# Two layers of cross-attention and quantised feed-forward over 32 sequences

A Trainium2 kernel in raw Bass, and a series of changes to it. Each change is traced through the code, then its result is given.

All 32 sequences stay in the SBUF tensor `x`, and four blocks run on it: `layer0_attention`, `layer0_ffn`, `layer1_attention` and `layer1_ffn`. The attention blocks walk 16 pairs of sequences with two pairs before a hardware loop and two after it; the feed-forward blocks walk 8 turns of four sequences. In each block the vector engine takes normalisation statistics, gpsimd raises `var` to the power -0.5, the tensor engine multiplies and transposes into PSUM banks, and the scalar engine evacuates banks; in every block but `layer0_ffn` it also applies `Exp` or `Silu`. Counting semaphores with thresholds in the pair, sequence or turn number order the engines. Within one engine the `Steps` helper counts completed instructions, and `leave` asserts that a loop body recorded exactly the steps given to `enter`.

## The inputs

The reference program's inputs, by name, type and shape:

~~~text
x: float32 [32, 128, 128]
ctx_1024: float32 [32, 77, 128]
mask_BxSxS2_ik0: int32 [32, 128, 77]
mask_1x1xSxS2_ik0: int32 [1, 1, 128, 77]
L0_xattn_Wq: float32 [128, 1024]
L0_xattn_Wk: float32 [128, 1024]
L0_xattn_Wv: float32 [128, 1024]
L0_xattn_Wo: float32 [1024, 128]
L0_ffn_kernel: float32 [128, 128]
L0_ffn_bias: float32 [128]
L0_ffn_a: float32 [128, 16]
L0_ffn_b: float32 [16, 128]
L1_xattn_Wq_w: float32 [128, 128]
L1_xattn_Wq_b: float32 [128]
L1_xattn_Wk_w: float32 [128, 128]
L1_xattn_Wk_b: float32 [128]
L1_xattn_Wv_w: float32 [128, 128]
L1_xattn_Wv_b: float32 [128]
L1_xattn_Wo_w: float32 [128, 128]
L1_xattn_Wo_b: float32 [128]
L1_ffn_w_gate: float32 [512, 128]
L1_ffn_w_up: float32 [512, 128]
L1_ffn_w_down: float32 [128, 512]
~~~

## The kernel

This version passes the check below. Parts that the changes do not touch are left out, as marked.

~~~python
from contextlib import ExitStack
import numpy as np
import concourse.bass as bass
from concourse import mybir
ALU = mybir.AluOpType
ACT = mybir.ActivationFunctionType
F32 = mybir.dt.float32
BF16 = mybir.dt.bfloat16
I32 = mybir.dt.int32
AX = mybir.AxisListType.X
R_ADD = bass.bass_isa.ReduceOp.add
R_MAX = bass.bass_isa.ReduceOp.max
B, S, D, KL = 32, 128, 128, 77
PAIRS = B // 2
H0, DK0 = 16, 64
H1, DK1 = 16, 8
TILES = H0 * DK0 // 128
FF = 512
EPS = 1e-5
MASKED = -float(2 ** 30)
MAGIC = 1.5 * 2.0 ** 23
CROW = 96
FOLD = CROW + H0
KP = 80
KM, KR = 64, 13
RPAD = 16
def constants():
    import ml_dtypes
    bf = ml_dtypes.bfloat16
    inv = (1.0 / 10000.0 ** (np.arange(0, DK0, 2, dtype=np.float32) / DK0)).astype(np.float32)
    ang = np.arange(S, dtype=np.float32)[None, :] * inv[(np.arange(128) % DK0) // 2][:, None]
    cos, sin = np.cos(ang).astype(np.float32), np.sin(ang).astype(np.float32)
    sin[0::2] *= -1
    rope = np.stack([cos / 8, sin / 8, cos, sin], 1).astype(np.float32)
    fold0 = np.zeros((FOLD, H0, KL), np.float32)
    for h in range(H0):
        fold0[np.arange(KL), h, np.arange(KL)] = 1
        fold0[CROW + h, h, :] = -1
    sel = np.zeros((80, TILES, 128), np.float32)
    for t in range(TILES):
        for part in range(3):
            for e in range(2):
                sel[32 * part + 8 * (t // 4) + 4 * e + t % 4, t, 64 * e:64 * e + 64] = 1
    fold1 = np.zeros((FOLD, 10, 128), np.float32)
    for h in range(H1):
        t, o = h // 2, 64 * (h % 2)
        fold1[np.arange(KM), t, o + np.arange(KM)] = 1
        fold1[CROW + h, t, o:o + KM] = -1
        t, o = 8 + h // 8, RPAD * (h % 8)
        fold1[KM + np.arange(KR), t, o + np.arange(KR)] = 1
        fold1[CROW + h, t, o:o + KR] = -1
    rows = np.arange(128)
    blk = (rows[:, None] // DK1 == np.arange(H1)[None, :]).astype(np.float32)
    half = (rows[:, None] // 64 == np.arange(2)[None, :]).astype(np.float32)
    eighth = ((rows[:, None] // RPAD == np.arange(8)[None, :]) & (rows[:, None] % RPAD < KR)).astype(np.float32)
    return {
        "c_rope": rope, "c_id": np.eye(128, dtype=np.float32), "c_idb": np.eye(128).astype(bf),
        "c_fold0": fold0.astype(bf), "c_sel": sel.astype(bf), "c_fold1": fold1.astype(bf),
        "c_blocks": np.concatenate([blk, half, eighth], 1),
    }
class Steps:
    def __init__(self, engine, sem):
        self.engine, self.sem, self.n, self.base = engine, sem, 0, 0
    def did(self, instruction):
        self.n += 1
        return instruction.then_inc(self.sem, 1)
    def wait(self):
        self.engine.wait_ge(self.sem, self.base + self.n)
    def link(self, instruction):
        self.did(instruction)
        self.wait()
    def enter(self, i, first, per):
        self.before, self.per = self.n, per
        self.base, self.n = i * per + (self.before - first * per), 0
    def leave(self, turns):
        assert self.n == self.per, (self.n, self.per)
        self.base, self.n = 0, self.before + self.per * turns
def layer0_attention(nc, ctx, t):
    sb = lambda name, shape, dt: ctx.enter_context(nc.sbuf_tensor("a0_" + name, shape, dt))
    sem = lambda name: ctx.enter_context(nc.semaphore("a0_" + name))
    x = t["x"]
    wq, wk, wv = (sb(n, [128, 1024], F32) for n in ("wq", "wk", "wv"))
    wo = sb("wo", [128, TILES, D], F32)
    rope = sb("rope", [128, 4, S], F32)
    fold_w = sb("fold_w", [FOLD, H0, KL], BF16)
    sel = sb("sel", [80, TILES, 128], BF16)
    ctx_in = [sb(f"ctx_in{i}", [KL, 2, D], F32) for i in range(2)]
    mask_in = [sb(f"mask_in{i}", [S, 2, KL], I32) for i in range(2)]
    am = [sb(f"am{i}", [S, 2, FOLD], BF16) for i in range(2)]
# ... lines 90 to 108 left out
    st6 = sb("st6", [S, 2, 6], F32)
    mv = sb("mv", [S, 2, 2], F32)
    kept = sb("kept", [S, 2], F32)
    var = sb("var", [S, 2], F32)
    rstd = sb("rstd", [S, 2], F32)
    scale = sb("scale", [S, 2], F32)
# ... lines 115 to 118 left out
    setup = sem("setup")
    stats_ready, rstd_ready, xhat_ready = sem("stats_ready"), sem("rstd_ready"), sem("xhat_ready")
    a_full, a_free = [sem(f"a_full{i}") for i in range(2)], [sem(f"a_free{i}") for i in range(2)]
    s_full, s_free = [sem(f"s_full{i}") for i in range(3)], [sem(f"s_free{i}") for i in range(3)]
# ... lines 123 to 127 left out
    ROPES = 7
    SM_BANK = (ps[1], ps[2], ps[0], pm)
    SM_FULL, SM_FREE = (s_full[1], s_full[2], s_full[0], m_full), (s_free[1], s_free[2], s_free[0], last_maxima)
    SM_COUNT = (lambda b: 2 * b, lambda b: 2 * b, lambda b: 3 * b, lambda b: 2 * b)
    ST_BANK = (0, 1, 2, 0)
    ST_COUNT = (lambda b: 3 * b + 1, lambda b: 2 * b + 1, lambda b: 2 * b + 1, lambda b: 3 * b + 2)
    SM_HEADS = ((0, 2, 4, 6, 8, 10), (1, 3, 5, 7, 9, 11), (12, 14), (13, 15))
    ST_HEADS = ((0, 2, 4, 6), (1, 3, 5, 7), (8, 10, 12, 14), (9, 11, 13, 15))
    PV_COUNT = (lambda b: 3 * b, lambda b: 4 * b, lambda b: 3 * b + 1, lambda b: 4 * b + 1)
    R_COUNT = (lambda b: 3 * b + 2, lambda b: 4 * b + 2)
    OUT_COUNT = lambda b: 4 * b + 3
    def pairs_loop(engine, slot, steps=None, per=0):
        for p in (0, 1):
            slot(2 * p, p, p % 2, 0, True)
            slot(2 * p + 1, p, p % 2, 1, True)
        with engine.Fori(1, PAIRS // 2 - 1) as i:
            if steps:
                steps.enter(i, 1, per)
            for half in range(2):
                p = 2 * i + half
                for j in range(2):
                    slot(4 * i + 2 * half + j, p, half, j, True)
        if steps:
            steps.leave(PAIRS // 2 - 2)
        for p in (PAIRS - 2, PAIRS - 1):
            for j in range(2):
                slot(2 * p + j, p, p % 2, j, p < PAIRS - 1)
    block = ctx.enter_context(nc.Block())
    @block.sync
    def _(sp):
        for dst, src in ((wq, t["Wq0"]), (wk, t["Wk0"]), (wv, t["Wv0"]), (rope, t["c_rope"])):
            sp.dma_start(dst[:], src).then_inc(weights_in, 16)
        sp.dma_start(wo[:], t["Wo0"].rearrange("(t p) n -> p t n", p=128)).then_inc(weights_in, 16)
        sp.dma_start(fold_w[:], t["c_fold0"]).then_inc(weights_in, 16)
        sp.dma_start(sel[:], t["c_sel"]).then_inc(weights_in, 16)
        def sums_turn(b):
            sp.wait_ge(o_free[1], PV_COUNT[3](b) + 1)
            sp.dma_start(sums[:], sum_row[DK0:DK0 + 1, :, :]).then_inc(sums_in, 16)
        def load(p, P):
            sp.dma_start(ctx_in[P][:], t["ctx"][bass.ds(2 * p, 2)].rearrange("b k d -> k b d")).then_inc(inputs_in[P], 16)
            sp.dma_start(mask_in[P][:], t["mask0"][bass.ds(2 * p, 2)].rearrange("b s k -> s b k")).then_inc(inputs_in[P], 16)
        def slot(b, p, P, j, more):
            if j == 0 and more:
                load_next(p, P)
            sums_turn(b)
        def load_next(p, P):
            if isinstance(p, int) and p + 2 >= PAIRS:
                return
            sp.wait_ge(a_free[0], a_count(p, 0) + 1)
            load(p + 2, P)
        load(0, 0)
        load(1, 1)
        pairs_loop(sp, slot)
    @block.gpsimd
    def _(pool):
        steps = Steps(pool, pool_step)
        for i in range(2):
            nc.gpsimd.memset(am[i][:, :, KL:CROW], 0.0).then_inc(setup, 1)
            nc.gpsimd.memset(vs[i][:, :, :, DK0:DK0 + 1], 1.0).then_inc(setup, 1)
        nc.gpsimd.memset(rec_parts[:], 0.0).then_inc(setup, 1)
        nc.gpsimd.memset(t["minus_half"][:], -0.5).then_inc(setup, 1)
        pool.wait_ge(setup, 6)
        pool.wait_ge(weights_in, 7 * 16)
        def pre(p):
            pool.wait_ge(stats_ready, p + 1)
            nc.gpsimd.tensor_tensor(rstd[:], var[:], t["minus_half"][:, 0:2], ALU.pow).then_inc(rstd_ready, 1)
        def rope_turn(p, P, k):
            pool.wait_ge(a_free[(k + 1) % 2], a_count(p, k + 1) + 1)
            if k < 4:
                n, (a, c) = 4, (S, 2 * S)
                out = qr[P][:, 2 * k:2 * k + 2, :, :].rearrange("p t j s -> p (t j) s")
                table = rope[:, 1:2, :].broadcast_to([128, n, S])
                width = S
            else:
                lo, hi = 3 * (k - 4), min(3 * (k - 4) + 3, TILES)
                n = 2 * (hi - lo)
                out = kr[P][:, lo:hi, :, :].rearrange("p t j s -> p (t j) s")
                table = rope[:, 3:4, 0:KL].broadcast_to([128, n, KL])
                width = KL
            tv = turned[k % 2][:, 0:n * width].rearrange("p (n s) -> p n s", s=width)
            sv = straight[k % 2][:, 0:n * width].rearrange("p (n s) -> p n s", s=width)
            steps.link(nc.gpsimd.tensor_tensor(tv, tv, table, ALU.mult))
            nc.gpsimd.tensor_tensor(out, sv, tv, ALU.add).then_inc(roped, 1)
        pre(0)
        for k in range(7):
            rope_turn(0, 0, k)
        def slot(b, p, P, j, more):
            if j == 0 and more:
                pre(p + 1)
                for k in range(7):
                    rope_turn(p + 1, 1 - P, k)
        pairs_loop(pool, slot, steps, 14)
    @block.vector
    def _(dve):
        steps = Steps(dve, dve_step)
        def pre(p, P):
            dve.wait_ge(inputs_in[P], 32 * (p // 2) + 32 if isinstance(p, int) else (p - P) * 16 + 32)
            steps.link(nc.vector.tensor_scalar(am[P][:, :, 0:KL], mask_in[P][:], 0.0, MASKED, ALU.is_equal, ALU.mult))
            steps.did(nc.vector.tensor_reduce(kept[:], am[P][:, :, 0:KL], AX, ALU.max))
            for j in range(2):
                steps.did(nc.vector.bn_stats(st6[:, j, :], x[:, 2 * p + j, :]))
            steps.wait()
            steps.did(nc.vector.memset(var[:], EPS))
            for j in range(2):
                steps.did(nc.vector.bn_aggr(mv[:, j, :], st6[:, j, :]))
            steps.wait()
            nc.vector.tensor_tensor(var[:], mv[:, :, 1], var[:], ALU.add).then_inc(stats_ready, 1)
            steps.link(nc.vector.tensor_scalar(kept[:], kept[:], -1.0, None, ALU.is_ge))
            dve.wait_ge(rstd_ready, p + 1)
            steps.link(nc.vector.tensor_tensor(scale[:], rstd[:], kept[:], ALU.mult))
            for j in range(2):
                last = nc.vector.tensor_scalar(xhat[:, j, :], x[:, 2 * p + j, :], mv[:, j, 0:1], scale[:, j:j + 1],
                                               ALU.subtract, ALU.mult)
                if j == 0:
                    steps.did(last)
            last.then_inc(xhat_ready, 1)
# ... lines 244 to 256 left out
        def maxima(b, P, j, m):
            dve.wait_ge(SM_FULL[m], SM_COUNT[m](b) + 1)
            n, first = len(SM_HEADS[m]), CROW + SM_HEADS[m][0]
            nc.vector.tensor_reduce(am[P][:, j, first:first + 2 * n - 1:2],
                                    SM_BANK[m][:, 0:n * KL].rearrange("p (h k) -> p h k", k=KL),
                                    AX, ALU.max).then_inc(SM_FREE[m], 1)
# ... lines 263 to 270 left out
        def normalise(b):
            for r in range(2):
                dve.wait_ge(o_full[r], R_COUNT[r](b) + 1)
                nc.vector.tensor_tensor(oTn[:, 4 * r:4 * r + 4, :], po[r][:].rearrange("p (t s) -> p t s", s=S),
                                        oT[:, 4 * r:4 * r + 4, :], ALU.mult).then_inc(o_free[r], 1)
        def residual(b):
            dve.wait_ge(o_full[1], OUT_COUNT(b) + 1)
            nc.vector.tensor_tensor(x[:, b, :], po[1][:, 0:D], x[:, b, :], ALU.add).then_inc(o_free[1], 1)
        dve.wait_ge(t["x_in"], t["x_in_all"])
        dve.wait_ge(setup, 6)
# ... lines 281 to 284 left out
        for m in range(4):
            maxima(0, 0, 0, m)
        def slot(b, p, P, j, more):
            if j == 0:
                if more:
# ... lines 290 to 299 left out
                        rope_turn(p + 1, 1 - P, k)
                residual(b)
            else:
                if more:
                    for m in range(4):
                        maxima(b + 1, 1 - P, 0, m)
                reciprocals(b)
                normalise(b)
                residual(b)
        pairs_loop(dve, slot, steps, 54)
    @block.scalar
    def _(act):
        def transposed(p, P):
            act.wait_ge(a_full[0], a_count(p, 0) + 1)
            nc.scalar.copy(xT[:], pa[0][:, 0:2 * S])
            nc.scalar.copy(ctxT[:], pa[0][:, 2 * S:2 * S + 2 * KL]).then_inc(a_free[0], 1)
        def values_in(p, P, v):
            act.wait_ge(a_full[v % 2], a_count(p, 8 + v) + 1)
            nc.scalar.copy(vs[P][:, v // 2, 8 * (v % 2):8 * (v % 2) + 8, 0:DK0],
# ... lines 319 to 349 left out
        fold_in(0)
        def slot(b, p, P, j, more):
            exps(b)
            if j == 0:
# ... lines 354 to 370 left out
    def _(pe):
# ... lines 372 to 460 left out
        turn_maxima(0, 0, 0)
        def slot(b, p, P, j, more):
            scores(b, P, j)
            if j == 0:
# ... lines 465 to 493 left out
def layer0_ffn(nc, ctx, t):
    sb = lambda name, shape, dt: ctx.enter_context(nc.sbuf_tensor("f0_" + name, shape, dt))
    sem = lambda name: ctx.enter_context(nc.semaphore("f0_" + name))
    x, bank = t["x"], t["bank"]
    G = 4
    TURNS = B // G
# ... lines 500 to 508 left out
    lora_turned, lora_sbuf, lora_done, w_ready = (sem(n) for n in ("lora_turned", "lora_sbuf", "lora_done", "w_ready"))
    stats_ready, rstd_ready, xhat_ready, bias_added = (sem(n) for n in ("stats_ready", "rstd_ready", "xhat_ready", "bias_added"))
    turned, xT_ready, product, added = (sem(n) for n in ("turned", "xT_ready", "product", "added"))
    pT, pY, pL = bank[0], bank[1:3], bank[3]
    block = ctx.enter_context(nc.Block())
    @block.sync
    def _(sp):
        sp.dma_start(w[:], t["Wf0"]).then_inc(weights_in, 16)
        sp.dma_start(lora_a[:], t["la"]).then_inc(weights_in, 16)
        sp.dma_start(lora_b[:], t["lb"]).then_inc(weights_in, 16)
        sp.dma_start(bias[:, 0, :], t["bf0"].rearrange("(a d) -> a d", a=1).broadcast_to([S, D])).then_inc(weights_in, 16)
    @block.gpsimd
    def _(pool):
        pool.wait_ge(row_max, 1)
        nc.gpsimd.partition_all_reduce(wstep[:, 0:1], wmax[:], 128, R_MAX).then_inc(step_max, 1)
        def turn(g):
            pool.wait_ge(stats_ready, g + 1)
            nc.gpsimd.tensor_tensor(rstd[:], var[:], t["minus_half"][:, 0:G], ALU.pow).then_inc(rstd_ready, 1)
            pool.wait_ge(xhat_ready, g + 1)
            rows = x[:, bass.ds(G * g, G), :]
            nc.gpsimd.tensor_tensor(rows, rows, bias[:].broadcast_to([S, G, D]), ALU.add).then_inc(bias_added, 1)
        with pool.Fori(0, TURNS) as g:
            turn(g)
    @block.vector
    def _(dve):
        steps = Steps(dve, dve_step)
        dve.wait_ge(weights_in, 64)
        nc.vector.tensor_reduce(wmax[:], w[:], AX, ALU.max, apply_absolute_value=True).then_inc(row_max, 1)
        dve.wait_ge(step_max, 1)
        steps.link(nc.vector.tensor_scalar(wstep[:, 1:2], wstep[:, 0:1], 1.0 / 7.0, None, ALU.mult))
        steps.link(nc.vector.reciprocal(winv[:], wstep[:, 1:2]))
        steps.link(nc.vector.tensor_scalar(w[:], w[:], winv[:, 0:1], MAGIC, ALU.mult, ALU.add))
        steps.link(nc.vector.tensor_scalar(w[:], w[:], MAGIC, 7.0, ALU.subtract, ALU.min))
        steps.link(nc.vector.tensor_scalar(w[:], w[:], -8.0, wstep[:, 1:2], ALU.max, ALU.mult))
        dve.wait_ge(lora_turned, 1)
        nc.vector.tensor_copy(lora_aT[:], pL[0:16, 0:D]).then_inc(lora_sbuf, 1)
        dve.wait_ge(lora_done, 1)
        nc.vector.tensor_tensor(w[:], pL[:, D:2 * D], w[:], ALU.add).then_inc(w_ready, 1)
        def normalise(g):
            for j in range(G):
                steps.did(nc.vector.bn_stats(st6[:, j, :], x[:, G * g + j, :]))
            steps.wait()
            steps.did(nc.vector.memset(var[:], EPS))
            for j in range(G):
                steps.did(nc.vector.bn_aggr(mv[:, j, :], st6[:, j, :]))
            steps.wait()
            nc.vector.tensor_tensor(var[:], mv[:, :, 1], var[:], ALU.add).then_inc(stats_ready, 1)
            dve.wait_ge(rstd_ready, g + 1)
            dve.wait_ge(turned, g)
            for j in range(G):
                last = nc.vector.tensor_scalar(xhat[:, j, :], x[:, G * g + j, :], mv[:, j, 0:1], rstd[:, j:j + 1],
                                               ALU.subtract, ALU.mult)
                if j < G - 1:
                    steps.did(last)
            last.then_inc(xhat_ready, 1)
        def residual(g, bk):
            dve.wait_ge(product, g + 1)
            dve.wait_ge(bias_added, g + 1)
            rows = x[:, bass.ds(G * g, G), :]
            nc.vector.tensor_tensor(rows, pY[bk][:].rearrange("p (j d) -> p j d", d=D), rows, ALU.add).then_inc(added, 1)
        normalise(0)
        with dve.Fori(0, TURNS // 2 - 1) as i:
            steps.enter(i, 0, 24)
            for half in range(2):
                normalise(2 * i + half + 1)
                residual(2 * i + half, half)
            steps.leave(TURNS // 2 - 1)
        normalise(TURNS - 1)
        residual(TURNS - 2, 0)
        residual(TURNS - 1, 1)
    @block.scalar
    def _(act):
        def turn(g):
            act.wait_ge(turned, g + 1)
            act.wait_ge(product, g)
            nc.scalar.copy(xT[:], pT[:].rearrange("p (j s) -> p j s", s=S)).then_inc(xT_ready, 1)
        with act.Fori(0, TURNS) as g:
            turn(g)
    @block.tensor
    def _(pe):
        pe.wait_ge(weights_in, 64)
        nc.tensor.transpose(pL[0:16, 0:D], lora_a[:], t["ident"][:]).then_inc(lora_turned, 1)
        pe.wait_ge(lora_sbuf, 1)
        nc.tensor.matmul(pL[:, D:2 * D], lora_aT[:], lora_b[:], start=True, stop=True).then_inc(lora_done, 1)
        pe.wait_ge(w_ready, 1)
        def turn(g, bk):
            pe.wait_ge(xhat_ready, g + 1)
            pe.wait_ge(xT_ready, g)
            for j in range(G):
                last = nc.tensor.transpose(pT[:, j * S:(j + 1) * S], xhat[:, j, :], t["ident"][:])
            last.then_inc(turned, 1)
            pe.wait_ge(xT_ready, g + 1)
            if bk == 0:
                pe.wait_ge(added, g)
            for j in range(G):
                last = nc.tensor.matmul(pY[bk][:, j * D:(j + 1) * D], xT[:, j, :], w[:], start=True, stop=True)
            last.then_inc(product, 1)
        with pe.Fori(0, TURNS // 2) as i:
            turn(2 * i, 0)
            turn(2 * i + 1, 1)
def layer1_attention(nc, ctx, t):
    sb = lambda name, shape, dt: ctx.enter_context(nc.sbuf_tensor("a1_" + name, shape, dt))
    sem = lambda name: ctx.enter_context(nc.semaphore("a1_" + name))
    x, bank = t["x"], t["bank"]
    wq, wk, wv, wo = (sb(n, [D, D], F32) for n in ("wq", "wk", "wv", "wo"))
    bq, bk = sb("bq", [D, 1], F32), sb("bk", [D, 1], F32)
    bv, bo = sb("bv", [S, 1, D], F32), sb("bo", [S, 1, D], F32)
# ... lines 616 to 622 left out
    ctx_in = [sb(f"ctx_in{i}", [KL, 2, D], F32) for i in range(2)]
    st6, mv = sb("st6", [S, 2, 6], F32), sb("mv", [S, 2, 2], F32)
    var, rstd = sb("var", [S, 2], F32), sb("rstd", [S, 2], F32)
    xhat = sb("xhat", [S, 2, D], F32)
    xT, ctxT = sb("xT", [D, 2 * S], F32), sb("ctxT", [D, 2 * KL], F32)
# ... lines 628 to 644 left out
    setup, masks_ready, mask_turned, kept_turned, fold_set = (
        sem(n) for n in ("setup", "masks_ready", "mask_turned", "kept_turned", "fold_set"))
    stats_ready, rstd_ready, xhat_ready, bias_added = (sem(n) for n in ("stats_ready", "rstd_ready", "xhat_ready", "bias_added"))
    a_full, a_free = [sem(f"a_full{i}") for i in range(2)], [sem(f"a_free{i}") for i in range(2)]
    s_full, s_free = [sem(f"s_full{i}") for i in range(3)], [sem(f"s_free{i}") for i in range(3)]
# ... lines 650 to 655 left out
    WEIGHTS = 16 * 12
    BLK, HALF, EIGHTH = (blocks[:, 0:16], blocks[:, 16:18], blocks[:, 18:26])
    def pairs_loop(engine, slot, steps=None, per=0):
        for p in (0, 1):
            for j in range(2):
                slot(2 * p + j, p, p % 2, j, True)
        with engine.Fori(1, PAIRS // 2 - 1) as i:
            if steps:
                steps.enter(i, 1, per)
            for half in range(2):
                for j in range(2):
                    slot(4 * i + 2 * half + j, 2 * i + half, half, j, True)
        if steps:
            steps.leave(PAIRS // 2 - 2)
        for p in (PAIRS - 2, PAIRS - 1):
            for j in range(2):
                slot(2 * p + j, p, p % 2, j, p < PAIRS - 1)
    block = ctx.enter_context(nc.Block())
    @block.sync
    def _(sp):
        for dst, src in ((mask[:], t["mask1"][0, 0]), (blocks[:], t["c_blocks"]), (fold_w[:], t["c_fold1"]),
                         (wq[:], t["Wq1"]), (wk[:], t["Wk1"]), (wv[:], t["Wv1"]), (wo[:], t["Wo1"]),
                         (bq[:], t["bq1"].rearrange("(d a) -> d a", a=1)), (bk[:], t["bk1"].rearrange("(d a) -> d a", a=1)),
                         (bv[:, 0, :], t["bv1"].rearrange("(a d) -> a d", a=1).broadcast_to([S, D])),
                         (bo[:, 0, :], t["bo1"].rearrange("(a d) -> a d", a=1).broadcast_to([S, D])),
                         (ampad[0:1, 0:1], t["c_idb"][0:1, 0:1])):
            sp.dma_start(dst, src).then_inc(weights_in, 16)
        def load(p, P):
            sp.dma_start(ctx_in[P][:], t["ctx"][bass.ds(2 * p, 2)].rearrange("b k d -> k b d")).then_inc(inputs_in[P], 16)
        def slot(b, p, P, j, more):
            if j == 0 and more and not (isinstance(p, int) and p + 2 >= PAIRS):
                sp.wait_ge(a_free[0], 2 * p + 1)
                load(p + 2, P)
        load(0, 0)
        load(1, 1)
        pairs_loop(sp, slot)
    @block.gpsimd
    def _(pool):
# ... lines 694 to 705 left out
        def pre(p):
            pool.wait_ge(stats_ready, p + 1)
            nc.gpsimd.tensor_tensor(rstd[:], var[:], t["minus_half"][:, 0:2], ALU.pow).then_inc(rstd_ready, 1)
            pool.wait_ge(xhat_ready, p + 1)
            rows = x[:, bass.ds(2 * p, 2), :]
            nc.gpsimd.tensor_tensor(rows, rows, bo[:].broadcast_to([S, 2, D]), ALU.add).then_inc(bias_added, 1)
        def spread_keys(p, P):
            pool.wait_ge(qk_ready, p + 1)
# ... lines 714 to 737 left out
        spread_values(0, 0)
        def slot(b, p, P, j, more):
            if j == 0 and more:
                pre(p + 1)
                spread_keys(p + 1, 1 - P)
                spread_values(p + 1, 1 - P)
        pairs_loop(pool, slot, steps, 8)
    @block.vector
    def _(dve):
# ... lines 747 to 753 left out
        steps.link(nc.vector.tensor_scalar(kept[:], kept[:], -1.0, float(np.float32(1) / np.sqrt(np.float32(DK1))),
                                           ALU.is_ge, ALU.mult))
        nc.vector.tensor_scalar(kept_row[:], t["ident"][:], 0.0, kept[:, 0:1], ALU.mult, ALU.add).then_inc(masks_ready, 1)
        dve.wait_ge(mask_turned, 1)
        steps.did(nc.vector.tensor_copy(fold[:], pm[:].bitcast(BF16)[0:FOLD, 0:S]))
        dve.wait_ge(kept_turned, 1)
        nc.vector.tensor_copy(kept_all[:], pa[0][:, 0:2 * S].rearrange("p (j s) -> p j s", s=S)).then_inc(fold_set, 1)
        steps.wait()
        def pre(p, P):
            for j in range(2):
                steps.did(nc.vector.bn_stats(st6[:, j, :], x[:, 2 * p + j, :]))
            steps.wait()
            steps.did(nc.vector.memset(var[:], EPS))
            for j in range(2):
                steps.did(nc.vector.bn_aggr(mv[:, j, :], st6[:, j, :]))
            steps.wait()
            nc.vector.tensor_tensor(var[:], mv[:, :, 1], var[:], ALU.add).then_inc(stats_ready, 1)
            dve.wait_ge(rstd_ready, p + 1)
            dve.wait_ge(a_free[0], 2 * p)
            for j in range(2):
                last = nc.vector.tensor_scalar(xhat[:, j, :], x[:, 2 * p + j, :], mv[:, j, 0:1], rstd[:, j:j + 1],
                                               ALU.subtract, ALU.mult)
                if j == 0:
                    steps.did(last)
            last.then_inc(xhat_ready, 1)
        def queries_keys(p, P):
            dve.wait_ge(a_full[1], p + 1)
            dve.wait_ge(keys_ready, 2 * p)
            nc.vector.tensor_scalar(k1[:], pa[1][:, 2 * S:2 * S + 2 * KL].rearrange("p (j k) -> p j k", k=KL),
                                    bk[:, 0:1], None, ALU.add).then_inc(qk_ready, 1)
            nc.vector.scalar_tensor_tensor(q1[P][:], pa[1][:, 0:2 * S].rearrange("p (j s) -> p j s", s=S), bq[:, 0:1],
                                           kept_all[:], ALU.add, ALU.mult).then_inc(a_free[1], 1)
        def values_in(p, P):
            dve.wait_ge(a_full[0], 2 * p + 2)
            dve.wait_ge(vals_ready, 2 * p)
            steps.did(nc.vector.tensor_tensor(vtmp[:].rearrange("p j m d -> p (j m) d"),
                                              pa[0][:].rearrange("p (n d) -> p n d", d=D),
                                              bv[:].broadcast_to([128, 4, D]), ALU.add))
            steps.wait()
            nc.vector.nop().then_inc(vals_in, 1)
# ... lines 794 to 802 left out
        def normalise(b):
            dve.wait_ge(o_full[0], b + 1)
            pv = po[0][:, 0:H1 * (DK1 + 1)].rearrange("p (h d) -> p h d", d=DK1 + 1)
            steps.link(nc.vector.reciprocal(rec[:], pv[:, :, DK1:]))
            nc.vector.tensor_tensor(out_n[:], pv[:, :, 0:DK1], rec[:].broadcast_to([S, H1, DK1]),
                                    ALU.mult).then_inc(o_free[0], 1)
        def residual(b):
            dve.wait_ge(o_full[1], 2 * b + 2)
            nc.vector.tensor_tensor(x[:, b, :], po[1][:, D:2 * D], x[:, b, :], ALU.add).then_inc(o_free[1], 1)
        pre(0, 0)
        queries_keys(0, 0)
        values_in(0, 0)
        maxima(0)
        def slot(b, p, P, j, more):
            if j == 0:
                if more:
# ... lines 819 to 822 left out
                    queries_keys(p + 1, 1 - P)
                    values_in(p + 1, 1 - P)
                dve.wait_ge(bias_added, p + 1)
                residual(b)
            else:
                if more:
                    maxima(b + 1)
                normalise(b)
                residual(b)
        pairs_loop(dve, slot, steps, 30)
    @block.scalar
    def _(act):
        def transposed(p, P):
            act.wait_ge(a_full[0], 2 * p + 1)
            if not (isinstance(p, int) and p == 0):
                act.wait_ge(a_full[0], 2 * p)
            view = pa[0][:, 2 * S:2 * S + 2 * KL].rearrange("p (j a k) -> p j a k", j=2, a=1)
            nc.scalar.copy(xT[:], pa[0][:, 0:2 * S])
            nc.scalar.copy(ctxT[:], pa[0][:, 2 * S:2 * S + 2 * KL])
            nc.scalar.copy(ctx2[:], view[:, :, :, 0:KM].broadcast_to([D, 2, 2, KM]))
            nc.scalar.copy(ctx8[:, :, :, 0:KR], view[:, :, :, KM:KL].broadcast_to([D, 2, 8, KR])).then_inc(a_free[0], 1)
        def casts(p, P):
            act.wait_ge(a_free[1], p + 1)
            nc.scalar.copy(q1b[P][:], q1[P][:])
            act.wait_ge(keys_ready, 2 * p + 2)
            nc.scalar.copy(keysb[P][:], keys[P][:]).then_inc(cast_done, 1)
        def fold_in(b):
            act.wait_ge(m_full, b + 1)
            nc.scalar.copy(fold[CROW:FOLD, :], pm[:].bitcast(BF16)[0:H1, 0:S]).then_inc(fold_ready, 1)
        def exps(b):
            for g in range(3):
                act.wait_ge(s_full[g], 2 * b + 2)
                n = 4 if g < 2 else 2
                nc.scalar.activation(probs[:, 4 * g:4 * g + n, :], ps[g][:, 0:n * S].rearrange("p (t s) -> p t s", s=S),
                                     ACT.Exp).then_inc(s_free[g], 1)
        def turned_out(b):
            act.wait_ge(o_full[1], 2 * b + 1)
            nc.scalar.copy(outT[:], po[1][:, 0:S]).then_inc(o_free[1], 1)
        act.wait_ge(setup, 3)
        act.wait_ge(fold_set, 1)
        transposed(0, 0)
        casts(0, 0)
        fold_in(0)
        def slot(b, p, P, j, more):
            exps(b)
            if j == 0:
                if more:
                    transposed(p + 1, 1 - P)
                fold_in(b + 1)
                turned_out(b)
                if more:
                    casts(p + 1, 1 - P)
            else:
                if more:
                    fold_in(b + 1)
                turned_out(b)
        pairs_loop(act, slot)
    @block.tensor
    def _(pe):
# ... lines 882 to 940 left out
        def values(b, P, j):
# ... lines 942 to 945 left out
            N = DK1 + 1
# ... lines 947 to 961 left out
        def b_pair(b, j):
            return (b - j) // 2 if isinstance(b, int) else pair_now[0]
# ... lines 964 to 968 left out
        turn_maxima(0)
        def slot(b, p, P, j, more):
            pair_now[0] = p
            scores(b, P, j)
# ... lines 973 to 993 left out
def layer1_ffn(nc, ctx, t):
    sb = lambda name, shape, dt: ctx.enter_context(nc.sbuf_tensor("f1_" + name, shape, dt))
    sem = lambda name: ctx.enter_context(nc.semaphore("f1_" + name))
    x, bank = t["x"], t["bank"]
    G = 4
    TURNS = B // G
    NC = FF // 128
# ... lines 1001 to 1021 left out
    dve_step, stats_ready, rstd_ready, xq_ready, x_turned, xqT_ready = (
        sem(n) for n in ("dve_step", "stats_ready", "rstd_ready", "xq_ready", "x_turned", "xqT_ready"))
    g_full, u_full, silu_ready, h_free, hq_ready, h_turned, hqT_ready, y_full, y_free = (
        sem(n) for n in ("g_full", "u_full", "silu_ready", "h_free", "hq_ready", "h_turned", "hqT_ready", "y_full", "y_free"))
    pX, pH, pG, pU, pY = bank[0], bank[1], bank[2:4], bank[4:6], bank[6:8]
    block = ctx.enter_context(nc.Block())
    @block.sync
    def _(sp):
        sp.dma_start(w_in[0][:], t["Wg"].rearrange("(c p) d -> p c d", p=128)).then_inc(weights_in, 16)
        sp.dma_start(w_in[1][:], t["Wu"].rearrange("(c p) d -> p c d", p=128)).then_inc(weights_in, 16)
        sp.dma_start(w_in[2][:], t["Wd"].rearrange("d (c p) -> d c p", p=128)).then_inc(weights_in, 16)
        def store(g):
            sp.wait_ge(y_free, G * g + G)
            sp.dma_start(t["out"][bass.ds(G * g, G)].rearrange("b s d -> s b d"),
                         x[:, bass.ds(G * g, G), :]).then_inc(t["x_out"], 16)
        with sp.Fori(0, TURNS) as g:
            store(g)
        sp.wait_ge(t["x_out"], 16 * TURNS)
    @block.gpsimd
    def _(pool):
        pool.wait_ge(w_sums, 1)
        nc.gpsimd.partition_all_reduce(w_mean[:], w_abs[:], 128, R_ADD).then_inc(w_means, 1)
        with pool.Fori(0, TURNS) as g:
            pool.wait_ge(stats_ready, g + 1)
            nc.gpsimd.tensor_tensor(rstd[:], var[:], t["minus_half"][:, 0:G], ALU.pow).then_inc(rstd_ready, 1)
    @block.vector
    def _(dve):
        steps = Steps(dve, dve_step)
        dve.wait_ge(weights_in, 48)
        for n in range(3):
            last = nc.vector.tensor_reduce(w_abs[:, n:n + 1], w_in[n][:].rearrange("p c d -> p (c d)"), AX, ALU.add,
                                           apply_absolute_value=True)
            if n < 2:
# ... lines 1055 to 1057 left out
        steps.link(nc.vector.tensor_scalar(w_mean[:], w_mean[:], 1.0 / (FF * D), 1e-5, ALU.mult, ALU.max))
        steps.did(nc.vector.tensor_scalar(down_step[:], w_mean[:, 2:3], 1.0 / 127.0, None, ALU.mult))
        steps.link(nc.vector.reciprocal(w_inv[:], w_mean[:]))
        for n in range(3):
            steps.link(nc.vector.tensor_scalar(w_in[n][:], w_in[n][:], w_inv[:, n:n + 1], MAGIC, ALU.mult, ALU.add))
            steps.link(nc.vector.tensor_scalar(w_in[n][:], w_in[n][:], MAGIC, 1.0, ALU.subtract, ALU.min))
            nc.vector.tensor_scalar(w_q[n][:], w_in[n][:], -1.0, None, ALU.max).then_inc(w_quant, 1)
        def normalise(g, half):
            for j in range(G):
                steps.did(nc.vector.bn_stats(st6[:, j, :], x[:, G * g + j, :]))
            steps.wait()
            steps.did(nc.vector.memset(var[:], EPS))
            for j in range(G):
                steps.did(nc.vector.bn_aggr(mv[:, j, :], st6[:, j, :]))
            steps.wait()
            nc.vector.tensor_tensor(var[:], mv[:, :, 1], var[:], ALU.add).then_inc(stats_ready, 1)
            dve.wait_ge(rstd_ready, g + 1)
            for j in range(G):
                steps.did(nc.vector.tensor_scalar(xhat[:, j, :], x[:, G * g + j, :], mv[:, j, 0:1], rstd[:, j:j + 1],
                                                  ALU.subtract, ALU.mult))
            steps.wait()
            steps.link(nc.vector.tensor_reduce(x_max[:], xhat[:], AX, ALU.max, apply_absolute_value=True))
            steps.link(nc.vector.tensor_scalar(x_step[:], x_max[:], 1e-5, 1.0 / 127.0, ALU.max, ALU.mult))
            steps.did(nc.vector.reciprocal(x_scale[:], x_step[:]))
            steps.did(nc.vector.tensor_scalar(g_step[half][:], x_step[:], w_mean[:, 0:1], None, ALU.mult))
            steps.did(nc.vector.tensor_scalar(u_step[half][:], x_step[:], w_mean[:, 1:2], None, ALU.mult))
            steps.wait()
            for j in range(G):
                steps.did(nc.vector.tensor_scalar(xhat[:, j, :], xhat[:, j, :], x_scale[:, j:j + 1], MAGIC,
                                                  ALU.mult, ALU.add))
            steps.wait()
            dve.wait_ge(x_turned, g)
            nc.vector.tensor_scalar(xq[:], xhat[:], MAGIC, None, ALU.subtract).then_inc(xq_ready, 1)
        def hidden(b, j, half):
            e = j % 2
# ... lines 1093 to 1101 left out
            steps.link(nc.vector.reciprocal(h_scale[:], h_step[:]))
            steps.link(nc.vector.tensor_scalar(hid[:], hid[:], h_scale[:, 0:1], MAGIC, ALU.mult, ALU.add))
            nc.vector.tensor_scalar(hq[e][:], hid[:], MAGIC, None, ALU.subtract).then_inc(hq_ready, 1)
        def residual(b, e):
            dve.wait_ge(y_full, b + 1)
            nc.vector.scalar_tensor_tensor(x[:, b, :], pY[e][:, 0:D], d_step[e][:, 0:1], x[:, b, :],
                                           ALU.mult, ALU.add).then_inc(y_free, 1)
        def turn(g, half, more, first):
            for j in range(G):
                hidden(G * g + j, j, half)
                if not (first and j == 0):
                    residual(G * g + j - 1, (j - 1) % 2)
                if j == 1 and more:
                    normalise(g + 1, 1 - half)
        normalise(0, 0)
        turn(0, 0, True, True)
        turn(1, 1, True, False)
        with dve.Fori(1, TURNS // 2 - 1) as i:
            steps.enter(i, 1, 84)
            turn(2 * i, 0, True, False)
            turn(2 * i + 1, 1, True, False)
            steps.leave(TURNS // 2 - 2)
        turn(TURNS - 2, 0, True, False)
        turn(TURNS - 1, 1, False, False)
        residual(B - 1, 1)
    @block.scalar
    def _(act):
        for n in range(3):
            act.wait_ge(w_turned, n + 1)
            nc.scalar.copy(wT[n][:], pX[:].bitcast(BF16)[:, 0:FF].rearrange("p (c d) -> p c d", d=128)).then_inc(w_ready, 1)
        def rows_in(g):
            act.wait_ge(x_turned, g + 1)
            nc.scalar.copy(xqT[:], pX[:].bitcast(BF16)[:, 0:FF].rearrange("p (j s) -> p j s", s=S)).then_inc(xqT_ready, 1)
        def gate(b, j, half):
            act.wait_ge(g_full, b + 1)
            nc.scalar.activation(silu[j % 2][:], pG[j % 2][:], ACT.Silu, scale=g_step[half][:, j:j + 1]).then_inc(silu_ready, 1)
        def hidden_in(b):
            act.wait_ge(h_turned, b + 1)
            nc.scalar.copy(hqT[:], pH[:].bitcast(BF16)[:, 0:FF].rearrange("p (c s) -> p c s", s=S)).then_inc(hqT_ready, 1)
        def turn(g, half, more):
            for j in range(G):
                b = G * g + j
                if j < G - 1 or more:
                    if j == G - 1:
                        rows_in(g + 1)
                    act.wait_ge(h_free, b)
                    gate(b + 1, (j + 1) % G, half if j < G - 1 else 1 - half)
                hidden_in(b)
        rows_in(0)
        gate(0, 0, 0)
        with act.Fori(0, TURNS // 2 - 1) as i:
            turn(2 * i, 0, True)
            turn(2 * i + 1, 1, True)
        turn(TURNS - 2, 0, True)
        turn(TURNS - 1, 1, False)
    @block.tensor
    def _(pe):
        for n in range(3):
            pe.wait_ge(w_quant, n + 1)
            pe.wait_ge(w_ready, n)
# ... lines 1162 to 1174 left out
        def b_minus(b, n):
            return max(b - n, 0) if isinstance(b, int) else b - n
        def down(b, e):
# ... lines 1178 to 1187 left out
            last.then_inc(y_full, 1)
        def turn(g, more):
            for j in range(G):
                b = G * g + j
                if j < G - 1:
                    gate_up(b + 1, j + 1)
                elif more:
                    rows(g + 1)
                    pe.wait_ge(xqT_ready, g + 2)
                    gate_up(b + 1, 0)
                down(b, j % 2)
# ... lines 1199 to 1205 left out
def build(nc, t):
    with ExitStack() as top:
        sb = lambda name, shape, dt: top.enter_context(nc.sbuf_tensor(name, shape, dt))
# ... lines 1209 to 1212 left out
        t["bank"] = [top.enter_context(nc.psum_tensor(f"bank{i}", [128, 512], F32)) for i in range(8)]
        t["x_in"] = top.enter_context(nc.semaphore("x_in"))
        t["ids_in"] = top.enter_context(nc.semaphore("ids_in"))
        t["x_out"] = top.enter_context(nc.semaphore("x_out"))
        CHUNKS = 4
# ... lines 1218 to 1221 left out
            def _(act):
                n = B // CHUNKS
                for i in range(CHUNKS):
                    act.dma_start(t["x"][:, n * i:n * i + n, :],
                                  t["x_dram"][n * i:n * i + n].rearrange("b s d -> s b d")).then_inc(t["x_in"], 16)
                act.dma_start(t["ident"][:], t["c_id"]).then_inc(t["ids_in"], 16)
                act.dma_start(t["identb"][:], t["c_idb"]).then_inc(t["ids_in"], 16)
# ... lines 1229 to 1231 left out
INPUTS = {
# ... lines 1233 to 1239 left out
def kernel(**inputs):
# ... lines 1241 to 1245 left out
    for name, a in {**named, **constants()}.items():
        arrays["in_" + name] = a
        t[name] = nc.dram_tensor("in_" + name, a.shape, mybir.dt.from_np(a.dtype), kind="ExternalInput").ap()
    t["out"] = nc.dram_tensor("out", (B, S, D), F32, kind="ExternalOutput").ap()
# ... lines 1250 to 1252 left out
~~~

## The check

Each version is built for the chip and then run in the instruction-level simulator with its race detector on. The run must end, and the outputs must be finite and agree with the reference within bounds. A version can fail by a data race (a PSUM bank conflict among them), a semaphore race, a deadlock, NaN or inf, wrong values, a read of memory that it has not written, or a refusal by the build. The simulator fills memory that was never written with NaN and refuses most reads of bytes that still belong to an earlier tile.

## Change 1, to the kernel above

This one passes the check and is taken as given; some later changes start from it.

~~~diff
--- before.py
+++ after.py
@@ -76,8 +76,8 @@
         assert self.n == self.per, (self.n, self.per)
         self.base, self.n = 0, self.before + self.per * turns
 def layer0_attention(nc, ctx, t):
-    sb = lambda name, shape, dt: ctx.enter_context(nc.sbuf_tensor("a0_" + name, shape, dt))
-    sem = lambda name: ctx.enter_context(nc.semaphore("a0_" + name))
+    sb = lambda name, shape, dt: ctx.enter_context(nc.sbuf_tensor(name, shape, dt))
+    sem = lambda name: ctx.enter_context(nc.semaphore(name))
     x = t["x"]
     wq, wk, wv = (sb(n, [128, 1024], F32) for n in ("wq", "wk", "wv"))
     wo = sb("wo", [128, TILES, D], F32)
@@ -227,11 +227,10 @@
             for j in range(2):
                 steps.did(nc.vector.bn_stats(st6[:, j, :], x[:, 2 * p + j, :]))
             steps.wait()
-            steps.did(nc.vector.memset(var[:], EPS))
             for j in range(2):
                 steps.did(nc.vector.bn_aggr(mv[:, j, :], st6[:, j, :]))
             steps.wait()
-            nc.vector.tensor_tensor(var[:], mv[:, :, 1], var[:], ALU.add).then_inc(stats_ready, 1)
+            nc.vector.tensor_scalar(var[:], mv[:, :, 1], EPS, None, ALU.add).then_inc(stats_ready, 1)
             steps.link(nc.vector.tensor_scalar(kept[:], kept[:], -1.0, None, ALU.is_ge))
             dve.wait_ge(rstd_ready, p + 1)
             steps.link(nc.vector.tensor_tensor(scale[:], rstd[:], kept[:], ALU.mult))
@@ -306,7 +305,7 @@
                 reciprocals(b)
                 normalise(b)
                 residual(b)
-        pairs_loop(dve, slot, steps, 54)
+        pairs_loop(dve, slot, steps, 52)
     @block.scalar
     def _(act):
         def transposed(p, P):
@@ -548,11 +547,10 @@
             for j in range(G):
                 steps.did(nc.vector.bn_stats(st6[:, j, :], x[:, G * g + j, :]))
             steps.wait()
-            steps.did(nc.vector.memset(var[:], EPS))
             for j in range(G):
                 steps.did(nc.vector.bn_aggr(mv[:, j, :], st6[:, j, :]))
             steps.wait()
-            nc.vector.tensor_tensor(var[:], mv[:, :, 1], var[:], ALU.add).then_inc(stats_ready, 1)
+            nc.vector.tensor_scalar(var[:], mv[:, :, 1], EPS, None, ALU.add).then_inc(stats_ready, 1)
             dve.wait_ge(rstd_ready, g + 1)
             dve.wait_ge(turned, g)
             for j in range(G):
@@ -568,7 +566,7 @@
             nc.vector.tensor_tensor(rows, pY[bk][:].rearrange("p (j d) -> p j d", d=D), rows, ALU.add).then_inc(added, 1)
         normalise(0)
         with dve.Fori(0, TURNS // 2 - 1) as i:
-            steps.enter(i, 0, 24)
+            steps.enter(i, 0, 22)
             for half in range(2):
                 normalise(2 * i + half + 1)
                 residual(2 * i + half, half)
@@ -763,11 +761,10 @@
             for j in range(2):
                 steps.did(nc.vector.bn_stats(st6[:, j, :], x[:, 2 * p + j, :]))
             steps.wait()
-            steps.did(nc.vector.memset(var[:], EPS))
             for j in range(2):
                 steps.did(nc.vector.bn_aggr(mv[:, j, :], st6[:, j, :]))
             steps.wait()
-            nc.vector.tensor_tensor(var[:], mv[:, :, 1], var[:], ALU.add).then_inc(stats_ready, 1)
+            nc.vector.tensor_scalar(var[:], mv[:, :, 1], EPS, None, ALU.add).then_inc(stats_ready, 1)
             dve.wait_ge(rstd_ready, p + 1)
             dve.wait_ge(a_free[0], 2 * p)
             for j in range(2):
@@ -829,7 +826,7 @@
                     maxima(b + 1)
                 normalise(b)
                 residual(b)
-        pairs_loop(dve, slot, steps, 30)
+        pairs_loop(dve, slot, steps, 28)
     @block.scalar
     def _(act):
         def transposed(p, P):
@@ -1066,11 +1063,10 @@
             for j in range(G):
                 steps.did(nc.vector.bn_stats(st6[:, j, :], x[:, G * g + j, :]))
             steps.wait()
-            steps.did(nc.vector.memset(var[:], EPS))
             for j in range(G):
                 steps.did(nc.vector.bn_aggr(mv[:, j, :], st6[:, j, :]))
             steps.wait()
-            nc.vector.tensor_tensor(var[:], mv[:, :, 1], var[:], ALU.add).then_inc(stats_ready, 1)
+            nc.vector.tensor_scalar(var[:], mv[:, :, 1], EPS, None, ALU.add).then_inc(stats_ready, 1)
             dve.wait_ge(rstd_ready, g + 1)
             for j in range(G):
                 steps.did(nc.vector.tensor_scalar(xhat[:, j, :], x[:, G * g + j, :], mv[:, j, 0:1], rstd[:, j:j + 1],
@@ -1117,7 +1113,7 @@
         turn(0, 0, True, True)
         turn(1, 1, True, False)
         with dve.Fori(1, TURNS // 2 - 1) as i:
-            steps.enter(i, 1, 84)
+            steps.enter(i, 1, 82)
             turn(2 * i, 0, True, False)
             turn(2 * i + 1, 1, True, False)
             steps.leave(TURNS // 2 - 2)
~~~

## Change 2, to the kernel above

~~~diff
--- before.py
+++ after.py
@@ -582,7 +582,8 @@
             act.wait_ge(turned, g + 1)
             act.wait_ge(product, g)
             nc.scalar.copy(xT[:], pT[:].rearrange("p (j s) -> p j s", s=S)).then_inc(xT_ready, 1)
-        with act.Fori(0, TURNS) as g:
+        turn(0)
+        with act.Fori(1, TURNS) as g:
             turn(g)
     @block.tensor
     def _(pe):
@@ -603,7 +604,9 @@
             for j in range(G):
                 last = nc.tensor.matmul(pY[bk][:, j * D:(j + 1) * D], xT[:, j, :], w[:], start=True, stop=True)
             last.then_inc(product, 1)
-        with pe.Fori(0, TURNS // 2) as i:
+        turn(0, 0)
+        turn(1, 1)
+        with pe.Fori(1, TURNS // 2) as i:
             turn(2 * i, 0)
             turn(2 * i + 1, 1)
 def layer1_attention(nc, ctx, t):
@@ -1149,7 +1152,9 @@
                 hidden_in(b)
         rows_in(0)
         gate(0, 0, 0)
-        with act.Fori(0, TURNS // 2 - 1) as i:
+        turn(0, 0, True)
+        turn(1, 1, True)
+        with act.Fori(1, TURNS // 2 - 1) as i:
             turn(2 * i, 0, True)
             turn(2 * i + 1, 1, True)
         turn(TURNS - 2, 0, True)
~~~

The change peels the first turns of the scalar and tensor loops in `layer0_ffn`, and of the scalar loop in `layer1_ffn`, into straight code before the loops. Two things are to be checked: whether the peeled turns and shortened loops together run each `g` once, in order and with its own `pY` bank, and whether the peeled waits on `product`, `added` and `h_free` get the same thresholds as before.

`TURNS` is 8. On the tensor engine the straight code runs `turn(0, 0)` and `turn(1, 1)`, and `pe.Fori(1, TURNS // 2)` gives `i` = 1, 2, 3, hence turns 2 to 7, even ones on `pY[0]` and odd ones on `pY[1]`. The `layer0_ffn` scalar engine runs `turn(0)`, then 1 to 7. In `layer1_ffn` it runs 0 and 1, the loop over `i` = 1, 2 gives 2 to 5, and the closing lines give 6 and 7. Each `g` occurs once, in ascending program order.

Every threshold is an expression in `g` or `b`. At `g` = 0 the scalar engine waits for `turned` 1 and `product` 0, and the tensor engine for `added` 0, the numbers that the loop computed at `i` = 0. A wait for 0 passes at once. Turn 1 has `bk` = 1 and skips `added`; turn 2 waits for `added` 2, which `residual` of turns 0 and 1 supplies before either bank is rewritten. In `layer1_ffn`, `b = G * g + j` makes the peeled `h_free` thresholds 0 to 7, and the loop continues at 8.

Verdict: it passes the check.

Result: the version passed the check.

## Change 3, on top of change 1

This one passes the check and is taken as given; a later change starts from it.

~~~diff
--- before.py
+++ after.py
@@ -76,8 +76,8 @@
         assert self.n == self.per, (self.n, self.per)
         self.base, self.n = 0, self.before + self.per * turns
 def layer0_attention(nc, ctx, t):
-    sb = lambda name, shape, dt: ctx.enter_context(nc.sbuf_tensor(name, shape, dt))
-    sem = lambda name: ctx.enter_context(nc.semaphore(name))
+    sb = lambda name, shape, dt: ctx.enter_context(nc.sbuf_tensor("a0_" + name, shape, dt))
+    sem = lambda name: ctx.enter_context(nc.semaphore("a0_" + name))
     x = t["x"]
     wq, wk, wv = (sb(n, [128, 1024], F32) for n in ("wq", "wk", "wv"))
     wo = sb("wo", [128, TILES, D], F32)
~~~

## Change 4, on top of change 1

~~~diff
--- before.py
+++ after.py
@@ -40,7 +40,7 @@
     for t in range(TILES):
         for part in range(3):
             for e in range(2):
-                sel[32 * part + 8 * (t // 4) + 4 * e + t % 4, t, 64 * e:64 * e + 64] = 1
+                sel[32 * part + 2 * t + e, t, 64 * e:64 * e + 64] = 1
     fold1 = np.zeros((FOLD, 10, 128), np.float32)
     for h in range(H1):
         t, o = h // 2, 64 * (h % 2)
~~~

The change renumbers the rows of the constant `sel`, so that tile `t` and half `e` select row `32 * part + 2 * t + e`. Two things are to be checked: whether the reciprocals reach the `sel` product in rows ordered by `2 * t + e` within each part, and whether the new rows are distinct and stay within the 16 rows that each part of `rec_parts` fills.

A tile of 128 rows holds two heads of 64, so tile `t` and half `e` stand for head `2 * t + e`. The replaced expression `8 * (t // 4) + 4 * e + t % 4` reads rows 0 to 15 as heads 0, 2, 4, 6, 1, 3, 5, 7, 8, 10, 12, 14, 9, 11, 13, 15. That is `ST_HEADS` written out group after group. The diff alters the constant alone: `ST_HEADS` and the copy `sp.dma_start(sums[:], sum_row[DK0:DK0 + 1, :, :])` stand unchanged, so the denominators keep the grouped order. Tile 0, half 1 now selects row 1, which belongs to head 2, while head 1 stands in row 4.

The new rows are distinct, run from 0 to 15 in each part and end at 64 + 15 = 79, inside the 80 rows of `sel`. Nothing goes out of bounds and no wait changes.

The two numberings agree only for heads 0, 7, 8 and 15. For the other 12 heads, `normalise` multiplies `oT` by the reciprocal of another head's softmax sum. Those weights no longer sum to one, and `residual` adds the wrong attention output into `x`.

Verdict: it gives wrong values.

Result: the version gave wrong values.

~~~text
output 0 (32, 128, 128): relative error 2.989e-01 (under 2e-2 is asked for); farthest at (1, 10, 60): -47.82148742675781 for -4.578493595123291
~~~

## Change 5, to the kernel above

~~~diff
--- before.py
+++ after.py
@@ -767,7 +767,7 @@
             for j in range(2):
                 steps.did(nc.vector.bn_aggr(mv[:, j, :], st6[:, j, :]))
             steps.wait()
-            nc.vector.tensor_tensor(var[:], mv[:, :, 1], var[:], ALU.add).then_inc(stats_ready, 1)
+            nc.vector.tensor_scalar(var[:], mv[:, :, 1], EPS, None, ALU.add).then_inc(stats_ready, 1)
             dve.wait_ge(rstd_ready, p + 1)
             dve.wait_ge(a_free[0], 2 * p)
             for j in range(2):
~~~

The change makes `pre` in `layer1_attention` add EPS to `mv[:, :, 1]` as an immediate, writing `var` without reading it, and keeps the `memset` of `var`. Two things are to be checked: whether the `memset` of `var` has completed before `tensor_scalar` writes the same bytes, and whether the steps recorded per loop turn still equal the 30 passed to `pairs_loop`.

`pre` issues `steps.did(nc.vector.memset(var[:], EPS))`, then two `bn_aggr` steps, then `steps.wait()`. That wait asks for every step recorded so far, the `memset` and both `bn_aggr` included, and `Steps` counts by `then_inc` on the instruction itself. The increment is therefore a completion, and the `memset` has finished when `tensor_scalar` is issued. `mv` is complete at the same point. The pool's `pow` on the previous pair's `var` raises `rstd_ready`, and the previous `pre` waited for `rstd_ready` at `p + 1`, so neither new write of `var` overtakes that read. The sum is the same: the VectorE page states that a constant scalar is an fp32 immediate, and the `memset` wrote the same EPS into an fp32 buffer.

Both the old add and the new one raise `stats_ready` directly and pass through neither `did` nor `link`. One `pre` still records 2 `bn_stats`, 1 `memset`, 2 `bn_aggr` and 1 `tensor_scalar`, six steps. The body's total stays at the 30 passed to `pairs_loop`, so the assertion in `leave` holds and all later thresholds are met.

Verdict: it passes the check.

Result: the version passed the check.

## Change 6, on top of change 3

~~~diff
--- before.py
+++ after.py
@@ -230,7 +230,7 @@
             for j in range(2):
                 steps.did(nc.vector.bn_aggr(mv[:, j, :], st6[:, j, :]))
             steps.wait()
-            nc.vector.tensor_scalar(var[:], mv[:, :, 1], EPS, None, ALU.add).then_inc(stats_ready, 1)
+            nc.vector.tensor_tensor(var[:], mv[:, :, 1], var[:], ALU.add).then_inc(stats_ready, 1)
             steps.link(nc.vector.tensor_scalar(kept[:], kept[:], -1.0, None, ALU.is_ge))
             dve.wait_ge(rstd_ready, p + 1)
             steps.link(nc.vector.tensor_tensor(scale[:], rstd[:], kept[:], ALU.mult))
~~~

The change makes `pre` in `layer0_attention` form `var` by a `tensor_tensor` add of `mv[:, :, 1]` and `var` in place of the immediate EPS. Two things are to be checked: whether `var` holds EPS in both columns each time this add reads it, and whether the steps recorded per loop turn equal the 52 passed to `pairs_loop`.

`var` in `layer0_attention` is `sb("var", [S, 2], F32)`, a buffer with no initial contents. In the version it starts from, `pre` has no `memset` of `var`: after `bn_stats` it waits, runs two `bn_aggr` into `mv`, waits again, and reaches the add. `bn_stats` writes `st6` and `bn_aggr` writes `mv`; neither touches `var`. The new line `nc.vector.tensor_tensor(var[:], mv[:, :, 1], var[:], ALU.add)` is thus the one instruction of `pre` that writes `var`, and it takes `var` as its second input. For pair 0 it reads both columns before anything has filled them, and a vector engine's read of memory that the version has not written fails the check.

The step count is sound. The add raises `stats_ready` and is not recorded by `steps`, so the body still records the 52 passed to `pairs_loop`, and no wait changes.

On a chip the values would be wrong as well. Pair 0 would add whatever bytes the buffer held, and each later pair would add the previous pair's sum in place of EPS. The first add in `pre` already ends the check.

Verdict: it reads memory that it has not written, or goes out of bounds.

Result: the version read memory that it had not written, or went out of bounds.

~~~text
RuntimeError: Attempt to read data for sbuf tensor a0_var (id: 53) accessed memory that's uninitialized
~~~

## Change 7, to the kernel above

~~~diff
--- before.py
+++ after.py
@@ -1149,7 +1149,9 @@
                 hidden_in(b)
         rows_in(0)
         gate(0, 0, 0)
-        with act.Fori(0, TURNS // 2 - 1) as i:
+        turn(0, 0, True)
+        turn(1, 1, True)
+        with act.Fori(1, TURNS // 2 - 1) as i:
             turn(2 * i, 0, True)
             turn(2 * i + 1, 1, True)
         turn(TURNS - 2, 0, True)
~~~

The change runs turns 0 and 1 of the scalar engine in `layer1_ffn` as straight code and starts its loop at 1. Two things are to be checked: whether the peeled turns, the loop and the two closing turns cover each `g` once and in order with its own `half` of `g_step`, and whether the peeled waits on `h_free`, `g_full` and `h_turned` keep the thresholds the tensor and vector engines meet.

`TURNS` is 8, so `act.Fori(1, TURNS // 2 - 1)` gives `i` = 1 and 2. The scalar engine runs turns 0 and 1 as straight code, 2 to 5 in the loop, and 6 and 7 after it. Even turns get `half` 0 and odd turns `half` 1. `gate(0, 0, 0)` precedes them, and turn 0 issues gates 1 to 3 with `g_step[0]` and, at `j` = 3, gate 4 with `1 - half`, that is `g_step[1]`. The vector engine fills the same halves: `normalise(0, 0)` first, then `normalise(1, 1)` inside its own `turn(0, 0, True, True)`.

`b = G * g + j` gives 0 to 3 in turn 0 and 4 to 7 in turn 1, the numbers `8 * i + j` and `8 * i + 4 + j` that the loop formed at `i` = 0. For `b` = 0 the waits are `h_free` 0, `g_full` 2 and `h_turned` 1; for `b` = 7 they are 7, 9 and 8, behind the wait of `rows_in(2)` for `x_turned` 3. The loop resumes at `b` = 8. The scalar engine issues the same increments of `silu_ready`, `xqT_ready` and `hqT_ready` in the same order, so the untouched tensor and vector streams meet every threshold.

Verdict: it passes the check.

Result: the version passed the check.
